# A change to a kernel

A Trainium2 kernel in raw Bass. Each change is traced through the code before it is run; then its result is given, and at the end why.

## The inputs

From the reference program:

~~~python
kernel_name = 'mk_decoder_preln_d2_seqx_r8_780c8b'
~~~

The reference program's inputs, by name, type and shape:

~~~text
x: float32 [64, 64, 128]
ctx_1024: float32 [64, 64, 128]
mask_Bx1x1xS2_ff0: float32 [64, 1, 1, 64]
L0_attn_W_qkv: float32 [128, 384]
L0_attn_b_qkv: float32 [384]
L0_attn_W_out: float32 [128, 128]
L0_attn_b_out: float32 [128]
L0_attn_w_sur: float32 [128]
L0_attn_b_sur: float32 []
L0_attn_threshold: float32 []
L0_xattn_tgt_bias: float32 [1, 1, 64, 64]
L0_xattn_src_wq: float32 [128, 128]
L0_xattn_src_bq: float32 [128]
L0_xattn_src_wk: float32 [128, 128]
L0_xattn_src_bk: float32 [128]
L0_xattn_src_wv: float32 [128, 128]
L0_xattn_src_bv: float32 [128]
L0_xattn_src_wo: float32 [128, 128]
L0_xattn_src_bo: float32 [128]
L0_xattn_tgt_wq: float32 [128, 128]
L0_xattn_tgt_bq: float32 [128]
L0_xattn_tgt_wk: float32 [128, 128]
L0_xattn_tgt_bk: float32 [128]
L0_xattn_tgt_wv: float32 [128, 128]
L0_xattn_tgt_bv: float32 [128]
L0_xattn_tgt_wo: float32 [128, 128]
L0_xattn_tgt_bo: float32 [128]
L0_xattn_lstm_w: float32 [384, 512]
L0_xattn_lstm_b: float32 [512]
L0_xattn_ffn_w1: float32 [128, 512]
L0_xattn_ffn_b1: float32 [512]
L0_xattn_ffn_w2: float32 [512, 128]
L0_xattn_ffn_b2: float32 [128]
L0_ffn_w_red: float32 [128, 16]
L0_ffn_wg: float32 [8, 16]
L0_ffn_W1: float32 [8, 128, 256]
L0_ffn_b1: float32 [8, 256]
L0_ffn_W2: float32 [8, 256, 128]
L0_ffn_b2: float32 [8, 128]
L1_attn_wq: float32 [128, 1024]
L1_attn_wk: float32 [128, 1024]
L1_attn_wv: float32 [128, 1024]
L1_attn_wo: float32 [1024, 128]
L1_attn_W1: float32 [16, 64, 64]
L1_attn_b1: float32 [16, 1, 64]
L1_attn_theta: float32 [16, 64, 1]
L1_attn_theta_bias: float32 [16, 1, 1]
L1_attn_alpha: float32 [64]
L1_attn_gamma: float32 [16, 1, 64]
L1_attn_beta: float32 [16, 1, 64]
L1_xattn_w1: float32 [128, 512]
L1_xattn_b1: float32 [512]
L1_xattn_w2: float32 [512, 128]
L1_xattn_b2: float32 [128]
L1_xattn_g1: float32 [128]
L1_xattn_beta1: float32 [128]
L1_xattn_g2: float32 [128]
L1_xattn_beta2: float32 [128]
L1_xattn_g3: float32 [128]
L1_xattn_beta3: float32 [128]
L1_ffn_gate_W: float32 [128, 8]
L1_ffn_W1: float32 [8, 128, 256]
L1_ffn_b1: float32 [8, 256]
L1_ffn_W2: float32 [8, 256, 128]
L1_ffn_b2: float32 [8, 128]
~~~

## The kernel

This version passes the check below. Parts that the changes do not touch are left out, as marked.

~~~python
from contextlib import ExitStack
import numpy as np
import concourse.bass as bass
from concourse import mybir
F32 = mybir.dt.float32
BF16 = mybir.dt.bfloat16
ACT = mybir.ActivationFunctionType
ALU = mybir.AluOpType
AX_X = mybir.AxisListType.X
P = 128
C = 128
SEQ = 64
BATCH = 64
TOKENS = SEQ * BATCH
TILES = TOKENS // P
GT = 4
GB = 2 * GT
GN = GT * P
GROUPS = TILES // GT
# ... lines 20 to 24 left out
BUFFERS = 3
# ... lines 26 to 30 left out
HID = 512
HC = HID // P
E = 8
EH = 256
EC = EH // P
RED = 16
TD = 64
TW = H * TD
LN_TURN = {"ln1": 0, "ln2": 1, "ln3": 0, "ln4": 1, "ln5": 0, "g1": 1, "g2": 2, "g3": 3, "ln6": 4}
NEG = -1e30
LN_AND_EXP = "natural_log_exp_and_others"
# ... lines 42 to 58 left out
        self.nc, self.I, self.out, self.sb, self.tiles, self.pair, self.bank = nc, I, out, sb, tiles, pair, bank
        self.x_all, self.gate0, self.gates123, self.arena, self.ident = x_all, gate0, gates123, arena, ident
        self.eps5, self.eps6, self.one, self.x_cur, self.ctx_cur, self.x_norm = eps5, eps6, one, x_cur, ctx_cur, x_norm
        self.lstm_wh, self.ln_vector, self.ln_scalar = lstm_wh, ln_vector, ln_scalar
        self.transpose_tiles, self.four_banks = transpose_tiles, four_banks
def bcast(ap, axis, count):
    a = ap.unsqueeze(axis)
    shape = list(a.shape)
    shape[axis] = count
    return a.broadcast_to(shape)
def finish_phase(nc, signals):
    for run in signals.runs():
        nc.multi_engine_barrier(list(nc.engines), sems_to_clear=run)
# ... lines 72 to 74 left out
def _build(nc, I, out, whole):
# ... lines 76 to 81 left out
    def bank(i):
        return pair[i // 2][:, (i % 2) * 512:(i % 2) * 512 + 512]
    x_all = sb("x_all", [P, TILES, C])
    gate0 = sb("gate0", [P, TOKENS])
    ident = sb("ident", [P, P])
    eps5 = sb("eps5", [P, 1])
    eps6 = sb("eps6", [P, 1])
    x_cur = sb("x_cur", [P, GT, C])
    ctx_cur = sb("ctx_cur", [P, GT, C])
    x_norm = sb("x_norm", [P, GT, C])
# ... lines 92 to 98 left out
    def ln_vector(e, S, tag, src, dst, affine=None):
# ... lines 100 to 115 left out
    def ln_scalar(e, S, tag):
        n = LN_TURN[tag]
        e.wait_ge(S["ln_moments"], GT * (n + 1))
        nc.scalar.activation(ln_logvar[:, :], ln_moments[:, :, 1], ACT.Ln, bias=eps5[:, 0:1])\
            .then_inc(S["ln_logvar"], 1)
        e.wait_ge(S["ln_logvar"], n + 1)
        nc.scalar.activation(ln_rstd[:, :], ln_logvar[:, :], ACT.Exp, scale=-0.5).then_inc(S["ln_rstd"], 1)
    def transpose_tiles(e, S, ready, ready_count, src, dst_bank, done):
        for t in range(GT):
            e.wait_ge(S[ready], ready_count(t))
            nc.tensor.transpose(dst_bank[:, t * P:(t + 1) * P], src[:, t, :], ident[:, :]).then_inc(S[done], 1)
# ... lines 127 to 140 left out
def phase_a(m, stack):
    four_banks = m.four_banks
    nc, I, tiles, pair, bank, ident = m.nc, m.I, m.tiles, m.pair, m.bank, m.ident
    x_all, gate0, gates123, x_cur, ctx_cur, x_norm = m.x_all, m.gate0, m.gates123, m.x_cur, m.ctx_cur, m.x_norm
    eps5, eps6, one, lstm_wh = m.eps5, m.eps6, m.one, m.lstm_wh
    ln_vector, ln_scalar, transpose_tiles = m.ln_vector, m.ln_scalar, m.transpose_tiles
# ... lines 147 to 166 left out
    xT = sb("xT", [P, GB, 2, SEQ])
# ... lines 168 to 191 left out
    with ExitStack() as sems:
        S = Signals(nc, sems)
# ... lines 194 to 218 left out
        with nc.Block() as block:
            @block.sync
            def _(sp):
                for dst, src in loads:
                    sp.dma_start(dst, src).then_inc(S["inputs_loaded"], 16)
                sp.wait_ge(S["inputs_loaded"], 16 * len(loads))
            @block.vector
            def _(dve):
# ... lines 227 to 248 left out
            def _(pool):
                nc.gpsimd.memset(ident[:, :], 0.0).then_inc(S["ident_cleared"], 1)
# ... lines 251 to 281 left out
    def turn_tensor(e, S, tag, u):
        e.wait_ge(S[f"{tag}_prob"], u + 1)
        for half in range(2):
            if u >= 1:
                e.wait_ge(S[f"{tag}_PT_act" if half == 0 else f"{tag}_PT_dve"], u)
            for p in range(4 * half, 4 * half + 4):
                tr = nc.tensor.transpose(pair[2][:, p * P:(p + 1) * P], score[:, u % BUFFERS, 2 * p:2 * p + 2, :],
                                         ident[:, :])
            tr.then_inc(S[f"{tag}_turned"], 1)
# ... lines 291 to 398 left out
    def back_vector(e, S, tag, u, kind, t):
# ... lines 400 to 407 left out
        nc.vector.tensor_tensor(o_tm[kind][:, t, :].rearrange("q (p two d) -> q p two d", two=2, d=D),
                                O[:, :, 0:2 * D].rearrange("q p (two d) -> q p two d", two=2),
                                bcast(row_rec[:, :, :], 3, D), ALU.mult).then_inc(S[f"{tag}_normed"], 1)
# ... lines 411 to 458 left out
    def context_tensor(pe, S):
        pe.wait_ge(S["ctx_loaded"], 16)
        pe.wait_ge(S["lor_V"], 2)
        for t in range(GT):
            tr = nc.tensor.transpose(bank(7)[:, t * P:(t + 1) * P], ctx_cur[:, t, :], ident[:, :])
        tr.then_inc(S["ctx_turned"], 1)
    def mapped_tensor(pe, S, side):
# ... lines 466 to 470 left out
        for t in range(GT):
            tr = nc.tensor.transpose(bank(7)[:, t * P:(t + 1) * P], mapped[:, t, side, :], ident[:, :])
        tr.then_inc(S["mapped_turned"], 1)
    def twice_scalar(dst, b):
        return nc.scalar.activation(dst, bcast(bank(b).rearrange("c (b s) -> c b s", b=GB), 2, 2), ACT.Copy)
    def ln1_turned_scalar(act, S):
        act.wait_ge(S["ln1_turned"], GT)
        nc.scalar.activation(x_once[:, :], bank(7), ACT.Copy).then_inc(S["ln1_T"], 1)
# ... lines 479 to 491 left out
    def mapped_q_scalar(act, S):
        act.wait_ge(S["mapped_turned"], 1)
        nc.scalar.activation(heads["lor"][0][:, :], bank(7), ACT.Copy).then_inc(S["lor_qT"], 1)
# ... lines 495 to 557 left out
    def mha_turn_tensor(pe, S, n, k):
        pe.wait_ge(S["mha_normed"], n_m)
        for t in range(GT):
            tr = nc.tensor.transpose(bank(6 + n)[:, t * P:(t + 1) * P], o_tm[k][:, t, :], ident[:, :])
        tr.then_inc(S["mha_o_turned"], 1)
# ... lines 563 to 574 left out
    def mha_turned_scalar(act, S, n, k):
        act.wait_ge(S["mha_o_turned"], n + 1)
        nc.scalar.activation(oT[k][:, :], bank(6 + n), ACT.Copy).then_inc(S["mha_oT"], 1)
# ... lines 578 to 585 left out
    def first_stage(S, ahead, behind):
        has_ahead, has_behind = ahead is not None, behind is not None
        with nc.Block() as block:
            @block.sync
            def _(sp):
                if has_ahead:
                    sp.dma_start(ctx_cur[:, :, :], tiles(I["ctx_1024"])[:, bass.ds(ahead * GT, GT), :])\
                        .then_inc(S["ctx_loaded"], 16)
                    if has_behind:
                        sp.wait_ge(S["mha_score_read"], GT)
                    for half in range(2):
                        sp.dma_start(src_cur[half * SEQ:(half + 1) * SEQ, :, :],
                                     masks[half][bass.ds(ahead * GT, GT), :].partition_broadcast(SEQ))\
                            .then_inc(S["mask_loaded"], 16)
                    sp.wait_ge(S["ctx_loaded"], 16)
                    sp.wait_ge(S["mask_loaded"], 32)
            @block.tensor
            def _(pe):
# ... lines 604 to 617 left out
                        transpose_tiles(pe, S, "ln_unit", lambda t: GT * LN_TURN["ln1"] + t + 1, x_norm, bank(7), "ln1_turned")
# ... lines 619 to 641 left out
                if has_ahead:
                    pe.wait_ge(S["lor_normed"], n_l)
                    for t in range(GT):
                        tr = nc.tensor.transpose(bank(7)[:, t * P:(t + 1) * P], o_tm["lor"][:, t, :], ident[:, :])
                    tr.then_inc(S["lor_o_turned"], 1)
# ... lines 647 to 657 left out
                    transpose_tiles(pe, S, "ln_unit", lambda t: GT * LN_TURN["ln2"] + t + 1, x_norm, bank(7), "ln2_turned")
# ... lines 659 to 668 left out
            def _(act):
# ... lines 670 to 699 left out
                if has_ahead:
                    act.wait_ge(S["lor_o_turned"], 1)
                    nc.scalar.activation(oT["src"][:, :], bank(7), ACT.Copy).then_inc(S["lor_oT"], 1)
# ... lines 703 to 708 left out
                    twice_scalar(xT[:, :, :, :], 7).then_inc(S["ln2_T"], 1)
# ... lines 710 to 714 left out
            def _(dve):
                for k in steps("mha"):
# ... lines 717 to 724 left out
                    if has_ahead and k == -2:
                        nc.vector.tensor_copy(x_cur[:, :, :], x_all[:, bass.ds(ahead * GT, GT), :])\
                            .then_inc(S["x_cur"], 1)
                        dve.wait_ge(S["x_cur"], 1)
# ... lines 729 to 743 left out
                if has_ahead:
                    dve.wait_ge(S["lor_y"], 1)
                    x_flat = x_cur[:, :, :].rearrange("q t c -> q (t c)")
                    nc.vector.tensor_tensor(x_flat, x_flat, bank(6), ALU.add).then_inc(S["lor_added"], 1)
# ... lines 748 to 762 left out
            def _(pool):
                for k in steps("mha"):
                    if has_behind:
                        step_gpsimd(pool, S, "mha", k)
                    if has_ahead and k == 2:
                        pool.wait_ge(S["lor_qk_sb"], GT)
                        nc.gpsimd.tensor_tensor(sq, qk[:, :, 0:2 * C], qk[:, :, 0:2 * C], ALU.mult)\
                            .then_inc(S["sq"], 1)
                for k in steps("lor"):
                    if has_ahead:
                        step_gpsimd(pool, S, "lor", k)
        finish_phase(nc, S)
    with ExitStack() as sems:
        S = Signals(nc, sems)
# ... lines 777 to 781 left out
def phase_b(m, stack):
    nc, I, bank, gate0, gates123, lstm_wh = m.nc, m.I, m.bank, m.gate0, m.gates123, m.lstm_wh
# ... lines 784 to 824 left out
    with ExitStack() as mem:
# ... lines 826 to 833 left out
        with ExitStack() as sems:
            S = Signals(nc, sems)
            with nc.Block() as block:
                @block.vector
                def _(dve):
                    for tag in ("moe0", "moe1"):
                        nc.vector.memset(w[tag + "_b2"][:, :], 0.0).then_inc(S["cleared"], 1)
                    nc.vector.memset(h[:, :], 0.0).then_inc(S["cleared"], 1)
                    nc.vector.memset(c[:, :], 0.0).then_inc(S["cleared"], 1)
# ... lines 843 to 847 left out
        def lstm_steps(S, first, with_loads):
            with nc.Block() as block:
                @block.tensor
                def _(pe):
# ... lines 852 to 878 left out
                def _(dve):
# ... lines 880 to 896 left out
                def _(act):
                    nc.scalar.preload_act_table(ACT.Sigmoid)
                    for k in range(LSTM_UNROLL):
                        act.wait_ge(S["gates"], 3 * k + 1)
                        nc.scalar.activation(cand[:, :], part_bank(0, k)[:, 0:BATCH], ACT.Tanh)\
                            .then_inc(S["cand"], 1)
                        act.wait_ge(S["gates"], 3 * k + 2)
                        nc.scalar.activation(sig[:, 0:2, :], part_bank(1, k)[:, 0:2 * BATCH].rearrange(
                            "c (j b) -> c j b", j=2), ACT.Sigmoid).then_inc(S["sig"], 1)
                        act.wait_ge(S["gates"], 3 * k + 3)
                        nc.scalar.activation(sig[:, 2, :], part_bank(2, k)[:, 0:BATCH], ACT.Sigmoid)\
                            .then_inc(S["sig_out"], 1)
                        act.wait_ge(S["c"], k + 1)
                        nc.scalar.activation(c_tanh[:, :], c[:, :], ACT.Tanh).then_inc(S["c_tanh"], 1)
                @block.gpsimd
                def _(pool):
                    for k in range(LSTM_UNROLL):
                        step = first + k
                        pool.wait_ge(S["h"], k + 1)
                        nc.gpsimd.tensor_copy(at0[:, :, bass.ds(step, 1)].rearrange("c b s -> c (b s)"), h[:, :])\
                            .then_inc(S["h_stored"], 1)
                if with_loads:
                    @block.sync
                    def _(sp):
                        for dst, src in loads:
                            sp.dma_start(dst, src).then_inc(arriving["weights_loaded"], 16)
# ... lines 923 to 928 left out
        with nc.Block() as block:
            @block.sync
            def _(sp):
                sp.wait_ge(arriving["weights_loaded"], 16 * len(loads))
# ... lines 933 to 941 left out
def prepare_c(m, w):
    nc, pair, bank, ident = m.nc, m.pair, m.bank, m.ident
    with ExitStack() as mem, ExitStack() as sems:
        S = Signals(nc, sems)
# ... lines 946 to 955 left out
        part = sb("bf16_part", [P, 2, TW], BF16)
# ... lines 957 to 961 left out
        with nc.Block() as block:
            @block.tensor
            def _(pe):
                for p in range(PAIRS):
                    tr = nc.tensor.transpose(pair[0][:, p * P:(p + 1) * P], w["fw_k"][:, p * P:(p + 1) * P], ident[:, :])
                tr.then_inc(S["wk_turned"], 1)
                for p in range(PAIRS):
                    tr = nc.tensor.transpose(pair[1][:, p * P:(p + 1) * P], w["fw_q"][:, p * P:(p + 1) * P], ident[:, :])
                tr.then_inc(S["wq_turned"], 1)
# ... lines 971 to 997 left out
            def _(act):
# ... lines 999 to 1009 left out
                nc.scalar.activation(w["fw_lr"][:, :].rearrange("q (p two) -> q two p", two=2),
                                     m.four_banks[:, 0:2, 0:PAIRS], ACT.Copy).then_inc(S["wk_theta_sb"], 1)
# ... lines 1012 to 1018 left out
            def _(dve):
                nc.vector.tensor_copy(be_mat, bcast(w["fw_be_col"][:, :], 2, P)).then_inc(S["be_mat"], 1)
# ... lines 1021 to 1055 left out
                for n, (name, ready) in enumerate((("fw_b", "b_less"), ("fw_gbe", "gbe"))):
# ... lines 1057 to 1059 left out
                    for k in range(PARTS):
                        nc.vector.tensor_copy(part[:, n, :], left).then_inc(S[f"{name}_parts"], 1)
# ... lines 1062 to 1082 left out
            def _(pool):
# ... lines 1084 to 1090 left out
                for e in range(E):
                    nc.gpsimd.memset(w["rank"][:, e:e + 1], float(E - e))
# ... lines 1093 to 1095 left out
                for k in range(PARTS):
                    if k >= 1:
                        pool.wait_ge(S["sel_made"], k)
                    nc.gpsimd.affine_select(out=sel[:, :, :], in_=sel[:, :, :], compare_op=ALU.not_equal, fill=1.0,
                                            base=-32 * k, pattern=[[-1, E], [0, P]], channel_multiplier=1)\
# ... lines 1101 to 1103 left out
                nc.gpsimd.tensor_copy(w["ident_bf16"][:, :], ident[:, :])
# ... lines 1105 to 1112 left out
        finish_phase(nc, S)
def phase_c(m, w):
    nc, I, tiles, pair, bank, ident, arena = m.nc, m.I, m.tiles, m.pair, m.bank, m.ident, m.arena
    x_all, gate0, x_cur, ctx_cur, x_norm = m.x_all, m.gate0, m.x_cur, m.ctx_cur, m.x_norm
    ln_vector, ln_scalar, transpose_tiles = m.ln_vector, m.ln_scalar, m.transpose_tiles
# ... lines 1118 to 1124 stand in the diff
    cw_rest = m.sb("cw_rest", [P, 2, GT, E], m.stack_c)
    cw_parts = w["cw_parts"]
    cwT_parts = m.sb("cwT_parts", [PART_ROWS, GN], m.stack_c, BF16)
    redT = part(3072, GN)
    cw = part(3584, 10 * GT * E).rearrange("q (k t e) -> q k t e", k=10, t=GT)
    cw_s = part(3904, 10 * GT).rearrange("q (k t) -> q k t", k=10)
# ... lines 1131 to 1136 stand in the diff
    zq = m.sb("fw_zq_sb", [P, TW], m.stack_c)
    sqq = m.sb("fw_sqq", [P, TW], m.stack_c)
    small = m.sb("fw_small", [P, 12, H], m.stack_c)
    eta = m.sb("fw_eta", [P, GT, H], m.stack_c)
    in_tiles = lambda ap: ap.rearrange("q (t c) -> q t c", t=GT)
    y = in_tiles(part(4096, GN))
    att = in_tiles(part(4608, GN))
    attT = part(5120, GN)
    ctxT = part(5632, GN)
    yT2 = part(6144, GN)
    att_s = part(6656, 4 * GT).rearrange("q (k t) -> q k t", k=4)
    xhid = part(7168, HC * GN).rearrange("k (c n) -> k c n", c=HC)
    x_front = in_tiles(part(9216, GN))
    att_out = in_tiles(part(9728, GN))
    frontT = part(10240, GN)
    result = in_tiles(part(10752, GN))
    by_head = lambda ap: ap.rearrange("q (h d) -> q h d", h=H)
    def lnT_scalar(act, S, tag, dst=None, b=7):
        act.wait_ge(S[f"{tag}_turned"], GT)
        nc.scalar.activation(xT[:, :] if dst is None else dst, bank(b), ACT.Copy).then_inc(S[f"{tag}_T"], 1)
    def hidden_tensor(pe, S, tag, src, chunks, banks):
        for c in chunks:
            if c >= len(banks):
                pe.wait_ge(S[f"{tag}_hid"], c - len(banks) + 1)
            nc.tensor.matmul(bank(banks[c % len(banks)]), w[tag + "_w1"][:, c * P:(c + 1) * P], src,
                             start=True, stop=True).then_inc(S[f"{tag}_pre"], 1)
    def dense_out_tensor(pe, S, tag, out_bank):
        for c in range(HC):
            pe.wait_ge(S[f"{tag}_hid"], c + 1)
            mm = nc.tensor.matmul(bank(out_bank), w[tag + "_w2"][:, c, :], hid_of[tag][:, c, :],
                                  start=(c == 0), stop=(c == HC - 1))
        mm.then_inc(S[f"{tag}_y"], 1)
    def dense_hidden_scalar(act, S, tag, c, banks):
        act.wait_ge(S[f"{tag}_pre"], c + 1)
        nc.scalar.activation(hid_of[tag][:, c, :], bank(banks[c % len(banks)]), ACT.Relu,
                             bias=w[tag + "_b1"][:, c:c + 1]).then_inc(S[f"{tag}_hid"], 1)
    def dense_sum_scalar(act, S, tag, out_bank):
        act.wait_ge(S[f"{tag}_y"], 1)
        nc.scalar.activation(yT_of[tag], bank(out_bank), ACT.Identity, bias=w[tag + "_b2"][:, 0:1])\
            .then_inc(S[f"{tag}_yT"], 1)
    def back_tensor(pe, S, tag, src, b):
        pe.wait_ge(S[f"{tag}_yT"], 1)
        for t in range(GT):
# ... lines 1180 to 1186 stand in the diff
    def weights_feature_major(S, tag):
        for t in range(GT):
            mm = nc.tensor.matmul(bank(4)[0:PART_ROWS, t * P:(t + 1) * P], cw_parts[:, t, :, :], w["ident_bf16"][:, :],
                                  start=True, stop=True)
        mm.then_inc(S[f"{tag}_cw_turned"], 1)
    def expert_biases_tensor(pe, S, tag):
        pe.wait_ge(S[f"{tag}_cwT"], 2)
        nc.tensor.matmul(bank(4), w[tag + "_b2"][:, :], cwT, start=True, stop=False)
    def expert_in_tensor(pe, S, tag, e):
        if e >= 2:
            pe.wait_ge(S[f"{tag}_scaled"], EC * (e - 1))
        nc.tensor.matmul(bank(2 + e % 2), w["sel"][:, e, :], cwT_parts[:, :], start=True, stop=True)\
            .then_inc(S[f"{tag}_cw_rows"], 1)
        for c in range(EC):
            i = EC * e + c
            if e >= 1:
                pe.wait_ge(S[f"{tag}_act"], i - 1)
            nc.tensor.matmul(bank(i % 2), w[tag + "_w1"][:, e, c * P:(c + 1) * P], xT[:, :],
                             start=True, stop=True).then_inc(S[f"{tag}_pre"], 1)
    def expert_out_tensor(pe, S, tag, e):
        for c in range(EC):
            i = EC * e + c
            pe.wait_ge(S[f"{tag}_scaled"], i + 1)
            nc.tensor.matmul(bank(4), w[tag + "_w2"][:, i, :], exp_hid[:, e % 2, c, :],
                             start=False, stop=(i == E * EC - 1)).then_inc(S[f"{tag}_used"], 1)
    def weights_scalar(act, S, tag):
        act.wait_ge(S[f"{tag}_cw_turned"], 1)
        nc.scalar.activation(cwT_parts[:, :], bank(4)[0:PART_ROWS, :], ACT.Copy).then_inc(S[f"{tag}_cwT"], 1)
        nc.scalar.activation(cwT, bank(4)[0:PART_ROWS, :], ACT.Copy).then_inc(S[f"{tag}_cwT"], 1)
    def expert_scalar(act, S, tag, e, func):
        for c in range(EC):
            i = EC * e + c
            act.wait_ge(S[f"{tag}_pre"], i + 1)
            if e >= 2:
                act.wait_ge(S[f"{tag}_used"], i - 3)
            nc.scalar.activation(exp_hid[:, e % 2, c, :], bank(i % 2), func, bias=w[tag + "_b1"][:, e, c:c + 1])\
                .then_inc(S[f"{tag}_act"], 1)
    def experts_sum_scalar(act, S, tag):
        act.wait_ge(S[f"{tag}_used"], E * EC)
        nc.scalar.activation(yT, bank(4), ACT.Copy).then_inc(S[f"{tag}_yT"], 1)
    def expert_vector(dve, S, tag, e):
        dve.wait_ge(S[f"{tag}_cw_rows"], e + 1)
        for c in range(EC):
            dve.wait_ge(S[f"{tag}_act"], EC * e + c + 1)
            nc.vector.tensor_tensor(exp_hid[:, e % 2, c, :], exp_hid[:, e % 2, c, :], bank(2 + e % 2), ALU.mult)\
                .then_inc(S[f"{tag}_scaled"], 1)
    def split_weights_vector(dve, S, tag):
        left = cw[:, 0]
        for k in range(PARTS):
            nc.vector.tensor_copy(cw_parts[:, :, k, 0:E], left).then_inc(S[f"{tag}_cw"], 1)
            if k < PARTS - 1:
                dve.wait_ge(S[f"{tag}_cw"], k + 1)
                nc.vector.tensor_tensor(cw_rest[:, k], left, cw_parts[:, :, k, 0:E], ALU.subtract)\
                    .then_inc(S[f"{tag}_cw_rest"], 1)
                dve.wait_ge(S[f"{tag}_cw_rest"], k + 1)
                left = cw_rest[:, k]
    def first_of_max(dve, S, tag, values, top, tmp, key, hot, n0):
        nc.vector.tensor_reduce(top, values, AX_X, ALU.max).then_inc(S[f"{tag}_sel"], 1)
        dve.wait_ge(S[f"{tag}_sel"], n0 + 1)
        nc.vector.tensor_tensor(tmp, values, bcast(top, 2, E), ALU.is_equal).then_inc(S[f"{tag}_sel"], 1)
        dve.wait_ge(S[f"{tag}_sel"], n0 + 2)
        nc.vector.tensor_tensor(tmp, tmp, bcast(w["rank"][:, :], 1, GT), ALU.mult).then_inc(S[f"{tag}_sel"], 1)
# ... lines 1249 to 1251 left out
        nc.vector.tensor_tensor(hot, tmp, bcast(key, 2, E), ALU.is_equal).then_inc(S[f"{tag}_sel"], 1)
        dve.wait_ge(S[f"{tag}_sel"], n0 + 5)
    def two_choices_vector(dve, S):
# ... lines 1255 to 1259 left out
        nc.vector.tensor_tensor(cw[:, 8], cw[:, 3], cw[:, 7], ALU.add).then_inc(S["choose"], 1)
        dve.wait_ge(S["choose"], 1)
        nc.vector.tensor_tensor(cw[:, 8], cw[:, 8], cw[:, 5], ALU.mult).then_inc(S["choose"], 1)
# ... lines 1263 to 1266 left out
        nc.vector.tensor_reduce(cw_s[:, 6], cw[:, 8], AX_X, ALU.add).then_inc(S["choose"], 1)
        dve.wait_ge(S["choose"], 4)
        nc.vector.tensor_scalar(cw_s[:, 7], cw_s[:, 6], 1e-8, None, ALU.add).then_inc(S["choose"], 1)
        dve.wait_ge(S["choose"], 5)
        nc.vector.reciprocal(cw_s[:, 8], cw_s[:, 7]).then_inc(S["choose"], 1)
# ... lines 1272 to 1276 left out
    def gate_exps_vector(dve, S, tag, b):
        dve.wait_ge(S[f"{tag}_logits"], 1)
        nc.vector.tensor_copy(cw[:, 1], bank(b)[:, 0:GT * E].rearrange("q (t e) -> q t e", t=GT))\
            .then_inc(S[f"{tag}_logits_sb"], 1)
        dve.wait_ge(S[f"{tag}_logits_sb"], 1)
        first_of_max(dve, S, tag, cw[:, 1], cw_s[:, 0], cw[:, 2], cw_s[:, 1], cw[:, 3], 0)
        nc.vector.tensor_tensor(cw[:, 4], cw[:, 1], bcast(cw_s[:, 0], 2, E), ALU.subtract)\
            .then_inc(S[f"{tag}_less_max"], 1)
        dve.wait_ge(S[f"{tag}_exp"], 1)
        nc.vector.tensor_reduce(cw_s[:, 2], cw[:, 5], AX_X, ALU.add).then_inc(S[f"{tag}_gate"], 1)
        dve.wait_ge(S[f"{tag}_gate"], 1)
        nc.vector.reciprocal(cw_s[:, 3], cw_s[:, 2]).then_inc(S[f"{tag}_gate"], 1)
        dve.wait_ge(S[f"{tag}_gate"], 2)
    def gate_exps_scalar(act, S, tag):
        act.wait_ge(S[f"{tag}_less_max"], 1)
        nc.scalar.activation(cw[:, 5], cw[:, 4], ACT.Exp).then_inc(S[f"{tag}_exp"], 1)
# ... lines 1293 to 1297 left out
    def attend_turn_tensor(pe, S, tag, b):
        pe.wait_ge(S[f"{tag}_prob"], 1)
        for t in range(GT):
            tr = nc.tensor.transpose(bank(b)[:, t * P:(t + 1) * P], att[:, t, :], ident[:, :])
        tr.then_inc(S[f"{tag}_turned"], 1)
# ... lines 1303 to 1311 left out
    def attend_turned_scalar(act, S, tag, b):
        act.wait_ge(S[f"{tag}_turned"], 1)
        nc.scalar.activation(attT, bank(b), ACT.Copy).then_inc(S[f"{tag}_probT"], 1)
    def attend_shift_vector(dve, S, tag, mask, b):
        dve.wait_ge(S[f"{tag}_score"], 1)
        nc.vector.scalar_tensor_tensor(out=att, in0=in_tiles(bank(b)), scalar=INV_SQRT_C,
                                       in1=bcast(w[mask][:, :], 1, GT), op0=ALU.mult, op1=ALU.add)\
# ... lines 1319 to 1322 left out
        nc.vector.tensor_tensor(att, att, bcast(att_s[:, 0], 2, P), ALU.subtract).then_inc(S[f"{tag}_less_max"], 1)
# ... lines 1324 to 1328 left out
    def attend_out_vector(dve, S, tag, b):
        dve.wait_ge(S[f"{tag}_rec"], 1)
        dve.wait_ge(S[f"{tag}_pv"], 1)
        nc.vector.tensor_tensor(att_out, in_tiles(bank(b)), bcast(att_s[:, 2], 2, C), ALU.mult)\
            .then_inc(S[f"{tag}_out"], 1)
# ... lines 1334 to 1340 stand in the diff
                                  start=True, stop=True)
        mm.then_inc(S["fw_lr"], 1)
        def head_pairs():
            for j in range(2 * PAIRS):
                p, side = divmod(j, 2)
# ... lines 1346 to 1349 left out
                nc.tensor.matmul(bank(4 + j % 4), w["fw_q" if side == 0 else "fw_k"][:, p * P:(p + 1) * P], xT[:, :],
# ... lines 1351 to 1360 left out
        for t in range(-1, GT + 1):
            new, old = t + 1, t - 1
            if new < GT:
                x_tile = xT[:, new * P:(new + 1) * P]
                if new >= 1:
                    pe.wait_ge(S["fw_unit"], new)
                with_row(pair[0], x_tile, w["fw_z"], w["fw_b_rows"], True).then_inc(S["fw_z"], 1)
                if new >= 1:
                    pe.wait_ge(S["fw_gxh"], new)
                with_row(pair[1], x_tile, w["fw_t"], w["fw_gbe_rows"], True).then_inc(S["fw_t"], 1)
            if old >= 0:
                pe.wait_ge(S["fw_unit2"], old + 1)
                pe.wait_ge(S["fw_A"], min(t + 1, GT))
                for p in range(PAIRS):
                    tr = nc.tensor.transpose(pair[2][:, p * P:(p + 1) * P], zq[:, p * P:(p + 1) * P], ident[:, :])
                tr.then_inc(S["fw_turned"], 1)
            if t == -1:
# ... lines 1378 to 1389 stand in the diff
                for p in range(PAIRS):
                    mm = nc.tensor.matmul(bank(4)[:, 0:C], fw_qT[:, p, last], w["fw_go"][:, p, :], start=False,
                                          stop=(p == PAIRS - 1))
                mm.then_inc(S["fw_y"], 1)
            if 0 <= t < GT:
                pe.wait_ge(S["fw_A"], t + 1)
                pe.wait_ge(S["fw_step"], t + 1)
                for b in range(2):
                    rows = slice(b * SEQ, (b + 1) * SEQ)
                    for h in range(H):
                        mm = nc.tensor.matmul(pair[3][rows, h * TD:(h + 1) * TD], SA[rows, h, :],
# ... lines 1401 to 1406 stand in the diff
                done = slice(0, t * P)
                nc.tensor.matmul(bank(0)[:, done], w["fw_qo"][:, :], xT[:, done], start=True, stop=False)
                for p in range(PAIRS):
                    mm = nc.tensor.matmul(bank(0)[:, done], w["fw_go"][:, p, :], fw_qT[:, p, done], start=False,
                                          stop=(p == PAIRS - 1))
                mm.then_inc(S["fw_y_before"], 1)
            if new < GT:
                if old >= 0:
                    pe.wait_ge(S["fw_turned_act"], old + 1)
                elif new >= 1:
                    pe.wait_ge(S["fw_A"], new)
                for b in range(2):
                    for h in range(H):
                        rows, cols = slice(TD * (h % 2), TD * (h % 2) + TD), slice((2 * new + b) * SEQ, (2 * new + b + 1) * SEQ)
                        mm = nc.tensor.matmul(bank(4 + h % 2)[b * SEQ:(b + 1) * SEQ, (h // 2) * SEQ:(h // 2 + 1) * SEQ],
# ... lines 1422 to 1428 stand in the diff
            act.wait_ge(S[f"{tag}_log"], count)
            nc.scalar.activation(dst, log, ACT.Exp, scale=-0.5).then_inc(S[f"{tag}_rstd"], 1)
        for t in range(-1, GT + 1):
            new, old = t + 1, t - 1
            if old >= 0:
                act.wait_ge(S["fw_zq"], old + 1)
                if old >= 1:
                    act.wait_ge(S["fw_var2"], old)
                nc.scalar.activation(sqq[:, :], pair[3][:, :], ACT.Square).then_inc(S["fw_sqq"], 1)
            if 0 <= t < GT:
                act.wait_ge(S["fw_kq"], t + 1)
                if t >= 1:
                    act.wait_ge(S["fw_zq"], t)
# ... lines 1442 to 1449 stand in the diff
                    act.wait_ge(S["fw_var"], new)
                nc.scalar.activation(z_sq, pair[0][:, :], ACT.Square).then_inc(S["fw_sqr"], 1)
            if t == -1:
# ... lines 1453 to 1464 stand in the diff
                for p in range(PAIRS):
                    act.wait_ge(S["fw_heads"], 2 * p + 1)
                    nc.scalar.activation(fw_qT[:, p, :], bank(4 + (2 * p) % 4), ACT.Copy).then_inc(S["fw_heads_act"], 1)
    def fast_vector(dve, S):
# ... lines 1469 to 1473 left out
        nc.vector.tensor_tensor(eta[:, :, :], bank(7)[:, 0:GT * H].rearrange("q (t h) -> q t h", t=GT),
                                bcast(w["fw_theta_b"][:, :], 1, GT), ALU.add).then_inc(S["fw_lr_in"], 1)
# ... lines 1476 to 1483 left out
        for t in range(-1, GT + 1):
            new, old = t + 1, t - 1
            if 0 <= t < GT:
                dve.wait_ge(S["fw_t"], t + 1)
                dve.wait_ge(S["fw_gx"], t + 1)
                nc.vector.tensor_tensor(grad, grad, pair[1][:, :], ALU.add).then_inc(S["fw_gxh"], 1)
                if t == 0:
                    keys(2)
            if old >= 0:
                dve.wait_ge(S["fw_sqq"], old + 1)
                nc.vector.tensor_reduce(small[:, 3, :], by_head(sqq[:, :]), AX_X, ALU.add).then_inc(S["fw_var2"], 1)
            if 0 <= t < GT:
                dve.wait_ge(S["fw_gxh"], t + 1)
# ... lines 1497 to 1499 left out
            if old >= 0:
                dve.wait_ge(S["fw2_rstd"], old + 1)
                if old >= 1:
                    dve.wait_ge(S["fw_turned"], old)
                nc.vector.tensor_tensor(by_head(zq[:, :]), by_head(pair[3]), bcast(small[:, 5, :], 2, TD), ALU.mult)\
                    .then_inc(S["fw_unit2"], 1)
            if 0 <= t < GT:
# ... lines 1507 to 1527 left out
                nc.vector.tensor_tensor(by_head(grad), by_head(grad), bcast(small[:, 8, :], 2, TD), ALU.mult)\
# ... lines 1529 to 1531 left out
            if new < GT:
                dve.wait_ge(S["fw_sqr"], new + 1)
                nc.vector.tensor_reduce(small[:, 0, :], by_head(z_sq), AX_X, ALU.add).then_inc(S["fw_var"], 1)
            if new < GT:
                dve.wait_ge(S["fw1_rstd"], new + 1)
                nc.vector.tensor_tensor(by_head(unit), by_head(pair[0]), bcast(small[:, 2, :], 2, TD), ALU.mult)\
# ... lines 1538 to 1541 left out
        before = slice(0, GT - 1)
        nc.vector.tensor_tensor(x_cur[:, before, :], x_cur[:, before, :],
# ... lines 1544 to 1546 left out
        nc.vector.tensor_tensor(x_cur[:, GT - 1, :], x_cur[:, GT - 1, :], bank(4)[:, 0:C], ALU.add)\
            .then_inc(S["fw_x"], 1)
        dve.wait_ge(S["fw_x"], 2)
        nc.vector.tensor_tensor(x_cur[:, :, :], x_cur[:, :, :], bcast(w["fw_beo"][:, :], 1, GT), ALU.add)\
            .then_inc(S["fw_added"], 1)
        dve.wait_ge(S["fw_added"], 1)
    def fast_gpsimd(pool, S):
        for t in range(GT):
            pool.wait_ge(S["fw_unit"], t + 1)
            if t >= 1:
                pool.wait_ge(S["fw_zq"], t)
            nc.gpsimd.tensor_tensor(grad, unit, w["fw_g2"][:, :], ALU.mult).then_inc(S["fw_gx"], 1)
            pool.wait_ge(S["fw_gxh"], t + 1)
            nc.gpsimd.tensor_tensor(sqr, grad, unit, ALU.mult).then_inc(S["fw_p"], 1)
# ... lines 1561 to 1640 stand in the diff
            def _(sp):
                if front is not None:
                    sp.dma_start(ctx_cur[:, :, :], tiles(I["ctx_1024"])[:, bass.ds(front * GT, GT), :])\
                        .then_inc(S["ctx_loaded"], 16)
                if back is not None:
                    sp.wait_ge(S["result"], 1)
                    sp.dma_start(tiles(m.out)[:, bass.ds(back * GT, GT), :], result).then_inc(S["stored"], 16)
                    sp.wait_ge(S["stored"], 16)
                if front is not None:
                    sp.wait_ge(S["ctx_loaded"], 16)
            @block.tensor
            def _(pe):
                def expert_in(e):
                    if back is not None:
                        expert_in_tensor(pe, S, "moe1", e)
                def expert_out(e):
                    if back is not None:
                        expert_out_tensor(pe, S, "moe1", e)
                ahead = front is not None
                if back is not None:
                    weights_feature_major(S, "moe1")
                if ahead:
                    transpose_tiles(pe, S, "ln_unit", lambda t: GT * LN_TURN["ln5"] + t + 1, y, bank(7), "ln5_turned")
                    pe.wait_ge(S["ctx_loaded"], 16)
                    for t in range(GT):
                        tr = nc.tensor.transpose(bank(6)[:, t * P:(t + 1) * P], ctx_cur[:, t, :], ident[:, :])
                    tr.then_inc(S["ctx_turned"], 1)
                if back is not None:
                    expert_biases_tensor(pe, S, "moe1")
# ... lines 1670 to 1705 left out
                    hidden_tensor(pe, S, "hid1", frontT, range(2), (5, 7))
                expert_out(7)
                if ahead:
                    hidden_tensor(pe, S, "hid1", frontT, range(2, HC), (5, 7))
# ... lines 1710 to 1712 left out
                    dense_out_tensor(pe, S, "hid1", 6)
                    back_tensor(pe, S, "hid1", yT2, 7)
                    transpose_tiles(pe, S, "ln_unit", lambda t: GT * LN_TURN["ln6"] + t + 1, x_norm, bank(5), "ln6_turned")
# ... lines 1716 to 1721 left out
            def _(act):
# ... lines 1723 to 1729 left out
                if ahead:
# ... lines 1731 to 1733 left out
                    nc.scalar.activation(ctxT, bank(6), ACT.Copy).then_inc(S["ctx_T"], 1)
# ... lines 1735 to 1771 left out
            def _(dve):
# ... lines 1773 to 1776 left out
                if ahead:
                    nc.vector.tensor_copy(x_front, x_all[:, bass.ds(front * GT, GT), :]).then_inc(S["x_front"], 1)
                    dve.wait_ge(S["x_front"], 1)
                    ln_vector(dve, S, "ln5", x_front, y)
                    dve.wait_ge(S["ln_unit"], GT * (LN_TURN["ln5"] + 1))
# ... lines 1782 to 1805 left out
                if back is not None:
# ... lines 1807 to 1810 left out
                    nc.vector.tensor_tensor(result, result, x_norm[:, :, :], ALU.add).then_inc(S["result"], 1)
                if ahead:
# ... lines 1813 to 1818 left out
                    nc.vector.tensor_tensor(x_cur[:, :, :], x_front, y, ALU.add).then_inc(S["x5"], 1)
# ... lines 1820 to 1824 left out
        S = Signals(nc, sems)
# ... lines 1826 to 1850 left out
~~~

## The check

Each version is built for the chip and then run in the instruction-level simulator with its race detector on. The run must end, and the outputs must be finite and agree with the reference within bounds. A version can fail by a data race, a semaphore race, a deadlock, NaN or inf, wrong values, a read of memory that it has not written, or a refusal by the build. The simulator fills memory that was never written with NaN and refuses most reads of bytes that still belong to an earlier tile.

## Change 1, to the kernel above

~~~diff
--- before.py
+++ after.py
@@ -1118,7 +1118,8 @@
     x_flat = x_cur[:, :, :].rearrange("q t c -> q (t c)")
     def part(at, n):
         return arena[:, at:at + n]
-    hid = part(0, HC * GN).rearrange("k (c n) -> k c n", c=HC)
+    hid = part(4096, HC * GN).rearrange("k (c n) -> k c n", c=HC)
+    dense_yT = part(4096 + HC * GN, GN)
     yT = part(2048, GN)
     exp_hid = part(0, 2 * EC * GN).rearrange("k (u c n) -> k u c n", u=2, c=EC)
     cwT = part(2560, GN)[0:PART_ROWS]
@@ -1131,6 +1132,7 @@
     fw_qT = part(0, PAIRS * GN).rearrange("r (p n) -> r p n", p=PAIRS)
     fw_kT = part(4096, PAIRS * GN).rearrange("r (p n) -> r p n", p=PAIRS)
     z_sq, sqr, unit, grad = (part(8192 + 1024 * n, 1024) for n in range(4))
+    done_T = z_sq[:, 0:(GT - 1) * P]
     xT = m.sb("c_xT", [P, GN], m.stack_c)
     h_cur = m.sb("h_cur", [P, GN], m.stack_c)
     SA = m.sb("fw_A", [P, H, SEQ], m.stack_c)
@@ -1180,7 +1182,7 @@
             tr = nc.tensor.transpose(bank(b)[:, t * P:(t + 1) * P], src[:, t * P:(t + 1) * P], ident[:, :])
         tr.then_inc(S[f"{tag}_back"], 1)
     hid_of = {"hid0": hid, "hid1": xhid}
-    yT_of = {"hid0": yT, "hid1": yT2}
+    yT_of = {"hid0": dense_yT, "hid1": yT2}
     def turn_weights_tensor(pe, S, tag):
         pe.wait_ge(S[f"{tag}_cw"], PARTS)
         weights_feature_major(S, tag)
@@ -1334,7 +1336,7 @@
         dve.wait_ge(S[f"{tag}_out"], 1)
         nc.vector.tensor_tensor(y, y, att_out, ALU.add).then_inc(S[f"{tag}_added"], 1)
         dve.wait_ge(S[f"{tag}_added"], 1)
-    def fast_tensor(pe, S):
+    def fast_tensor(pe, S, beside):
         pe.wait_ge(S["ln4_T"], 1)
         for t in range(GT):
             mm = nc.tensor.matmul(bank(7)[:, t * H:(t + 1) * H], xT[:, t * P:(t + 1) * P], w["fw_lr"][:, :],
@@ -1378,12 +1380,18 @@
                 head_pairs()
             if 0 <= t < GT:
                 with_row(pair[3], xT[:, t * P:(t + 1) * P], w["fw_zq"], w["fw_b_rows"], False)
+            if t == GT and beside:
+                pe.wait_ge(S["h_cur"], 1)
+                pe.wait_ge(S["fw_gxh"], GT)
+                hidden_tensor(pe, S, "hid0", h_cur[:, :], range(HC), (2, 3))
             if t == GT:
                 pe.wait_ge(S["fw_yT"], 1)
                 pe.wait_ge(S["fw_unit"], GT)
                 for n in range(GT - 1):
-                    tr = nc.tensor.transpose(bank(1)[:, n * P:(n + 1) * P], h_cur[:, n * P:(n + 1) * P], ident[:, :])
+                    tr = nc.tensor.transpose(bank(1)[:, n * P:(n + 1) * P], done_T[:, n * P:(n + 1) * P], ident[:, :])
                 tr.then_inc(S["fw_back"], 1)
+                if beside:
+                    dense_out_tensor(pe, S, "hid0", 0)
                 pe.wait_ge(S["fw_turned_act"], GT)
                 last = slice(old * P, GT * P)
                 nc.tensor.matmul(bank(4)[:, 0:C], xT[:, last], w["fw_qo"][:, :], start=True, stop=False)
@@ -1401,6 +1409,8 @@
                                               grad[rows, h * TD:(h + 1) * TD], start=False,
                                               stop=(b == 1 and h in (H // 2 - 1, H - 1)), skip_group_check=True)
                 mm.then_inc(S["fw_zq"], 1)
+                if beside:
+                    back_tensor(pe, S, "hid0", dense_yT, 2)
             if t == GT - 1:
                 pe.wait_ge(S["fw_turned_act"], t)
                 pe.wait_ge(S["fw_unit"], GT)
@@ -1422,7 +1432,7 @@
                                               fw_kT[rows, h // 2, cols], fw_qT[rows, h // 2, cols],
                                               start=True, stop=True)
                 mm.then_inc(S["fw_kq"], 1)
-    def fast_scalar(act, S):
+    def fast_scalar(act, S, beside):
         def rstd(src, log, dst, ready, count, tag):
             act.wait_ge(S[ready], count)
             nc.scalar.activation(log, src, ACT.Ln, bias=m.eps6[:, 0:1], scale=1.0 / TD).then_inc(S[f"{tag}_log"], 1)
@@ -1442,8 +1452,18 @@
                 nc.scalar.activation(SA[:, :, :].rearrange("k (p two) q -> k two p q", two=2),
                                      pair[2].rearrange("k (two p q) -> k two p q", two=2, p=PAIRS), ACT.Identity,
                                      bias=m.one[:, 0:1]).then_inc(S["fw_A"], 1)
+            if t == GT:
+                act.wait_ge(S["fw_y_before"], 1)
+                act.wait_ge(S["fw_var"], GT)
+                nc.scalar.activation(done_T, bank(0)[:, 0:old * P], ACT.Copy).then_inc(S["fw_yT"], 1)
+                if beside:
+                    for c in range(2):
+                        dense_hidden_scalar(act, S, "hid0", c, (2, 3))
             if old >= 0:
                 rstd(small[:, 3, :], small[:, 4, :], small[:, 5, :], "fw_var2", old + 1, "fw2")
+            if t == GT and beside:
+                for c in range(2, HC):
+                    dense_hidden_scalar(act, S, "hid0", c, (2, 3))
             if new < GT:
                 act.wait_ge(S["fw_z"], new + 1)
                 if new >= 1:
@@ -1453,12 +1473,11 @@
                 act.wait_ge(S["fw_lr_in"], 1)
                 nc.scalar.activation(eta[:, :, :], eta[:, :, :], ACT.Exp, scale=-1.0).then_inc(S["fw_lr_e"], 1)
             if old >= 0:
-                if t == GT:
-                    act.wait_ge(S["fw_y_before"], 1)
-                    nc.scalar.activation(h_cur[:, 0:old * P], bank(0)[:, 0:old * P], ACT.Copy).then_inc(S["fw_yT"], 1)
                 act.wait_ge(S["fw_turned"], old + 1)
                 nc.scalar.activation(fw_qT[:, :, old * P:(old + 1) * P], pair[2].rearrange("r (p q) -> r p q", p=PAIRS),
                                      ACT.Copy).then_inc(S["fw_turned_act"], 1)
+                if t == GT and beside:
+                    dense_sum_scalar(act, S, "hid0", 0)
             if new < GT:
                 rstd(small[:, 0, :], small[:, 1, :], small[:, 2, :], "fw_var", new + 1, "fw1")
             if t == -1:
@@ -1561,80 +1580,92 @@
             pool.wait_ge(S["fw_means"], t + 1)
             nc.gpsimd.tensor_tensor(by_head(sqr), by_head(unit), bcast(small[:, 7, :], 2, TD), ALU.mult)\
                 .then_inc(S["fw_u"], 1)
+    def middle_stage(S, group, following):
+        with nc.Block() as block:
+            @block.tensor
+            def _(pe):
+                transpose_tiles(pe, S, "ln_unit", lambda t: GT * LN_TURN["ln3"] + t + 1, x_norm, bank(7), "ln3_turned")
+                pe.wait_ge(S["ln3_T"], 1)
+                nc.tensor.matmul(bank(0)[0:RED, :], w["w_red"][:, :], xT[:, :], start=True, stop=True)\
+                    .then_inc(S["red"], 1)
+                pe.wait_ge(S["redT"], 1)
+                for t in range(GT):
+                    mm = nc.tensor.matmul(bank(1)[:, t * E:(t + 1) * E], redT[0:RED, t * P:(t + 1) * P],
+                                          w["wg_nT"][:, :], start=True, stop=True)
+                mm.then_inc(S["moe0_logits"], 1)
+                turn_weights_tensor(pe, S, "moe0")
+                expert_biases_tensor(pe, S, "moe0")
+                for e in range(E + 1):
+                    if e < E:
+                        expert_in_tensor(pe, S, "moe0", e)
+                    if e >= 1:
+                        expert_out_tensor(pe, S, "moe0", e - 1)
+                back_tensor(pe, S, "moe0", yT, 5)
+                transpose_tiles(pe, S, "ln_unit", lambda t: GT * LN_TURN["ln4"] + t + 1, x_norm, bank(7), "ln4_turned")
+                fast_tensor(pe, S, following is not None)
+            @block.scalar
+            def _(act):
+                nc.scalar.preload_act_table_set(LN_AND_EXP)
+                ln_scalar(act, S, "ln3")
+                lnT_scalar(act, S, "ln3")
+                act.wait_ge(S["red"], 1)
+                nc.scalar.activation(redT[0:RED, :], bank(0)[0:RED, :], ACT.Copy).then_inc(S["redT"], 1)
+                gate_exps_scalar(act, S, "moe0")
+                weights_scalar(act, S, "moe0")
+                for e in range(E):
+                    expert_scalar(act, S, "moe0", e, ACT.Gelu)
+                experts_sum_scalar(act, S, "moe0")
+                nc.scalar.preload_act_table_set(LN_AND_EXP)
+                ln_scalar(act, S, "ln4")
+                lnT_scalar(act, S, "ln4")
+                fast_scalar(act, S, following is not None)
+            @block.vector
+            def _(dve):
+                nc.vector.tensor_copy(x_cur[:, :, :], x_all[:, bass.ds(group * GT, GT), :]).then_inc(S["x_cur"], 1)
+                dve.wait_ge(S["x_cur"], 1)
+                nc.vector.tensor_tensor(x_flat, x_flat, bank(2), ALU.add).then_inc(S["dense_added"], 1)
+                dve.wait_ge(S["dense_added"], 1)
+                ln_vector(dve, S, "ln3", x_cur, x_norm)
+                gate_exps_vector(dve, S, "moe0", 1)
+                nc.vector.tensor_tensor(cw[:, 0], cw[:, 3], bcast(cw_s[:, 3], 2, E), ALU.mult)\
+                    .then_inc(S["moe0_choice"], 1)
+                dve.wait_ge(S["moe0_choice"], 1)
+                split_weights_vector(dve, S, "moe0")
+                for e in range(E):
+                    expert_vector(dve, S, "moe0", e)
+                dve.wait_ge(S["moe0_back"], 1)
+                nc.vector.tensor_tensor(x_flat, x_flat, bank(5), ALU.add).then_inc(S["moe0_added"], 1)
+                dve.wait_ge(S["moe0_added"], 1)
+                ln_vector(dve, S, "ln4", x_cur, x_norm)
+                fast_vector(dve, S)
+                nc.vector.tensor_copy(x_all[:, bass.ds(group * GT, GT), :], x_cur[:, :, :])
+            @block.gpsimd
+            def _(pool):
+                if following is not None:
+                    nc.gpsimd.tensor_copy(h_cur[:, :], gate0[:, bass.ds(following * GN, GN)]).then_inc(S["h_cur"], 1)
+                fast_gpsimd(pool, S)
+        finish_phase(nc, S)
     with ExitStack() as sems:
         S = Signals(nc, sems)
-        with nc.Fori(0, GROUPS) as g:
-            with nc.Block() as block:
-                @block.tensor
-                def _(pe):
-                    pe.wait_ge(S["h_cur"], 1)
-                    hidden_tensor(pe, S, "hid0", h_cur[:, :], range(HC), (0, 1, 2, 3))
-                    dense_out_tensor(pe, S, "hid0", 4)
-                    back_tensor(pe, S, "hid0", yT, 5)
-                    transpose_tiles(pe, S, "ln_unit", lambda t: GT * LN_TURN["ln3"] + t + 1, x_norm, bank(7), "ln3_turned")
-                    pe.wait_ge(S["ln3_T"], 1)
-                    nc.tensor.matmul(bank(0)[0:RED, :], w["w_red"][:, :], xT[:, :], start=True, stop=True)\
-                        .then_inc(S["red"], 1)
-                    pe.wait_ge(S["redT"], 1)
-                    for t in range(GT):
-                        mm = nc.tensor.matmul(bank(1)[:, t * E:(t + 1) * E], redT[0:RED, t * P:(t + 1) * P],
-                                              w["wg_nT"][:, :], start=True, stop=True)
-                    mm.then_inc(S["moe0_logits"], 1)
-                    turn_weights_tensor(pe, S, "moe0")
-                    expert_biases_tensor(pe, S, "moe0")
-                    for e in range(E + 1):
-                        if e < E:
-                            expert_in_tensor(pe, S, "moe0", e)
-                        if e >= 1:
-                            expert_out_tensor(pe, S, "moe0", e - 1)
-                    back_tensor(pe, S, "moe0", yT, 5)
-                    transpose_tiles(pe, S, "ln_unit", lambda t: GT * LN_TURN["ln4"] + t + 1, x_norm, bank(7), "ln4_turned")
-                    fast_tensor(pe, S)
-                @block.scalar
-                def _(act):
-                    nc.scalar.preload_act_table_set(LN_AND_EXP)
-                    for c in range(HC):
-                        dense_hidden_scalar(act, S, "hid0", c, (0, 1, 2, 3))
-                    dense_sum_scalar(act, S, "hid0", 4)
-                    ln_scalar(act, S, "ln3")
-                    lnT_scalar(act, S, "ln3")
-                    act.wait_ge(S["red"], 1)
-                    nc.scalar.activation(redT[0:RED, :], bank(0)[0:RED, :], ACT.Copy).then_inc(S["redT"], 1)
-                    gate_exps_scalar(act, S, "moe0")
-                    weights_scalar(act, S, "moe0")
-                    for e in range(E):
-                        expert_scalar(act, S, "moe0", e, ACT.Gelu)
-                    experts_sum_scalar(act, S, "moe0")
-                    nc.scalar.preload_act_table_set(LN_AND_EXP)
-                    ln_scalar(act, S, "ln4")
-                    lnT_scalar(act, S, "ln4")
-                    fast_scalar(act, S)
-                @block.vector
-                def _(dve):
-                    nc.vector.tensor_copy(x_cur[:, :, :], x_all[:, bass.ds(g * GT, GT), :]).then_inc(S["x_cur"], 1)
-                    dve.wait_ge(S["x_cur"], 1)
-                    dve.wait_ge(S["hid0_back"], 1)
-                    nc.vector.tensor_tensor(x_flat, x_flat, bank(5), ALU.add).then_inc(S["hid0_added"], 1)
-                    dve.wait_ge(S["hid0_added"], 1)
-                    ln_vector(dve, S, "ln3", x_cur, x_norm)
-                    gate_exps_vector(dve, S, "moe0", 1)
-                    nc.vector.tensor_tensor(cw[:, 0], cw[:, 3], bcast(cw_s[:, 3], 2, E), ALU.mult)\
-                        .then_inc(S["moe0_choice"], 1)
-                    dve.wait_ge(S["moe0_choice"], 1)
-                    split_weights_vector(dve, S, "moe0")
-                    for e in range(E):
-                        expert_vector(dve, S, "moe0", e)
-                    dve.wait_ge(S["moe0_back"], 1)
-                    nc.vector.tensor_tensor(x_flat, x_flat, bank(5), ALU.add).then_inc(S["moe0_added"], 1)
-                    dve.wait_ge(S["moe0_added"], 1)
-                    ln_vector(dve, S, "ln4", x_cur, x_norm)
-                    fast_vector(dve, S)
-                    nc.vector.tensor_copy(x_all[:, bass.ds(g * GT, GT), :], x_cur[:, :, :])
-                @block.gpsimd
-                def _(pool):
-                    nc.gpsimd.tensor_copy(h_cur[:, :], gate0[:, bass.ds(g * GN, GN)]).then_inc(S["h_cur"], 1)
-                    fast_gpsimd(pool, S)
-            finish_phase(nc, S)
+        with nc.Block() as block:
+            @block.tensor
+            def _(pe):
+                pe.wait_ge(S["h_cur"], 1)
+                hidden_tensor(pe, S, "hid0", h_cur[:, :], range(HC), (0, 1, 3, 4))
+                dense_out_tensor(pe, S, "hid0", 5)
+                back_tensor(pe, S, "hid0", dense_yT, 2)
+            @block.scalar
+            def _(act):
+                for c in range(HC):
+                    dense_hidden_scalar(act, S, "hid0", c, (0, 1, 3, 4))
+                dense_sum_scalar(act, S, "hid0", 5)
+            @block.gpsimd
+            def _(pool):
+                nc.gpsimd.tensor_copy(h_cur[:, :], gate0[:, 0:GN]).then_inc(S["h_cur"], 1)
+        finish_phase(nc, S)
+        with nc.Fori(0, GROUPS - 1) as g:
+            middle_stage(S, g, g + 1)
+        middle_stage(S, GROUPS - 1, None)
     def second_stage(S, front, back):
         with nc.Block() as block:
             @block.sync
~~~

### Trace

**Step 1. The diff, hunk by hunk.**
- Arena: `hid` moves from 0 to 4096 (4·512 columns, 4096..6144). New `dense_yT` covers 6144..6656.
- New `done_T = z_sq[:, 0:384]`, arena 8192..8576.
- `yT_of["hid0"]` becomes `dense_yT`.
- `fast_tensor` takes `beside`. At t == GT it adds waits on `h_cur` and `fw_gxh`, then `hidden_tensor` into banks 2, 3. The three transposes into bank 1 read `done_T`, and `dense_out_tensor` goes into bank 0.
- After `mm.then_inc(S["fw_zq"], 1)` it adds `if beside: back_tensor(pe, S, "hid0", dense_yT, 2)`.
- `fast_scalar` takes `beside`. At t == GT the `done_T` copy comes before `rstd(... "fw2")`, followed by hidden chunks 0, 1. Chunks 2, 3 follow that rstd. `dense_sum_scalar` follows the `fw_turned_act` copy.
- The loop body becomes `middle_stage(S, group, following)`. A prologue computes group 0's dense part into bank 2, the Fori covers GROUPS − 1 groups, and a last call passes None.

**Step 2. Sizes and the arena.** The parts `z_sq, sqr, unit, grad` are 1024 wide and zq is TW wide, so H = 16 and PAIRS = 8. `fw_qT` is 0..4096 and `fw_kT` is 4096..8192. Does the new `hid` overwrite live keys? The last key read is the PE's kq matmul with new = 3, at t = 2. ACT passes `act.wait_ge(S["fw_kq"], t + 1)` with value 4 at t = 3 before it can write `hid` at t = 4. That wait closes the question for both `hid` and `dense_yT`.

**Step 3. `done_T` over `z_sq`.** The last reader of `z_sq` is the DVE reduce that increments `fw_var` to 4. The new `act.wait_ge(S["fw_var"], GT)` precedes the copy. The PE transposes wait on `fw_yT`. This overlap is ordered.

**Step 4. Prologue and its bank 2 result.** h_cur is copied by Pool, hidden chunks use banks 0, 1, 3, 4, the sum uses bank 5, and the back transpose writes bank 2. `finish_phase` follows with a barrier and a clear of the signals. In `middle_stage` the DVE reads `bank(2)` first thing. PE first writes bank 2 in `expert_in_tensor` for e = 0, after `pe.wait_ge(S["moe0_cw"], PARTS)`, and those increments follow `dense_added` on DVE. The handover into group 0 is sound. The clear also means that `hid0_yT`, which the prologue raised to 1, starts at 0 in the middle stage.

**Step 5. Where does the new `back_tensor` sit?** The surrounding lines are:

`if 0 <= t < GT:` / `pe.wait_ge(S["fw_A"], t + 1)` / `pe.wait_ge(S["fw_step"], t + 1)` / loops / `mm.then_inc(S["fw_zq"], 1)` / `if beside:` / `back_tensor(...)`.

`if beside:` has the same indentation as `mm.then_inc(S["fw_zq"], 1)`, so it lies inside `if 0 <= t < GT`. It is therefore issued at t = 0, 1, 2, 3, and not at t = 4.

The first line of `back_tensor` is `pe.wait_ge(S[f"{tag}_yT"], 1)`, that is, hid0_yT ≥ 1. Who raises it within this stage? Only `dense_sum_scalar`, whose last line increments `{tag}_yT`. In `fast_scalar` it runs under `if t == GT and beside`, at t = 4.

**Step 6. Run by hand, group 0, following = g + 1, so beside is True.**
- t = −1: PE issues z, t, the head pairs and kq for new = 0. No new code is active.
- t = 0: PE issues z and t for new = 1, the zq row part, then the SA matmuls, and fw_zq becomes 1. Then PE waits for hid0_yT ≥ 1, and the value is 0. The kq matmuls for new = 1, which would raise `fw_kq` to 2, stand later in PE's stream.
- ACT at t = 1: `act.wait_ge(S["fw_zq"], 1)` passes and the square runs. Then `act.wait_ge(S["fw_kq"], 2)` is reached, and fw_kq is 1 because PE is stopped.
- ACT cannot reach t = 4, so `dense_sum_scalar` never issues and hid0_yT stays 0.

Could some other increment save it? The prologue's was cleared by `finish_phase` (step 4). No other printed line of the middle stage raises hid0_yT. The cycle is PE waiting on ACT's t = 4 work and ACT waiting on PE's kq for new = 1. It does not depend on timing.

**Step 7. Correctness of the t == GT order, apart from step 6.** PE at t = 4 first runs `pe.wait_ge(S["fw_unit2"], old + 1)`, value 4, and only afterwards `hidden_tensor`. DVE raises fw_unit2 to 4 after `dve.wait_ge(S["fw2_rstd"], 4)`. ACT's fourth fw2 rstd stands after `for c in range(2): dense_hidden_scalar(...)`, whose first line waits for hid0_pre ≥ 1, which is PE's hidden chunk 0. This gives ACT → PE → DVE → ACT, a second cycle that would stop the stage even if the first were absent.

**Step 8. Remaining places.** Banks 2, 3 at t = 4: `pe.wait_ge(S["fw_gxh"], GT)` follows DVE's last read of pair[1], so that is ordered. Bank 0 for `dense_out_tensor`: PE has waited on `fw_yT`, ACT's read of bank 0, and on `fw_unit` GT, DVE's read of pair[0]. That is ordered too. h_cur is written by Pool at the stage's start, after the barrier, and nothing else in the stage writes it now. The lines after `fw_back` on DVE are partly left out and are not judged. The last stage has beside False and skips the new waits, but it is never reached.

**Step 9. Weighing.** Before the stall, group 0 runs the expert part and the first fast step with ordered accesses, and no race or unwritten read shows in the printed lines. The first fault met is the wait on hid0_yT at t = 0 inside the `0 <= t < GT` block, certain on every schedule. The t = 4 cycle ranks behind it. The forecast is a hang in the first middle stage.

Verdict before the run: it deadlocks (chance of passing: 2 in 100).

### Result

The version deadlocked.

~~~text
DeadlockException: Deadlock detected!
simulate(): machine quiescent with 44 timeline(s) still parked — deadlock:
  core 0 I-4446: parked on SemWait { wait: SyncWait { sync_type: semaphore, id: 229, ant_name: Some("hid0_yT"), wait_mode: sem_ge_imm, wait_value: Some(1), wait_reg: None }, receive_overhead_ns: 29 }
  core 0 I-4885: parked on SemWait { wait: SyncWait { sync_type: semaphore, id: 106, ant_name: Some("fw_kq"), wait_mode: sem_ge_imm, wait_value: Some(2), wait_reg: None }, receive_overhead_ns: 4 }
  core 0 I-5134: parked on SemWait { wait: SyncWait { sync_type: semaphore, id: 165, ant_name: Some("fw2_rstd"), wait_mode: sem_ge_imm, wait_value: Some(1), wait_reg: None }, receive_overhead_ns: 7 }
[cut]
~~~

## Trying a fix

Steps 5 and 6 found it: PE parks on `hid0_yT` ≥ 1 at t = 0, ACT on `fw_kq` ≥ 2 at t = 1, and DVE on `fw2_rstd` ≥ 1. The cycle of step 7 at t = 4 needs mending too.

~~~diff
--- before.py
+++ after.py
@@ -1371,4 +1371,8 @@
                     pe.wait_ge(S["fw_gxh"], new)
                 with_row(pair[1], x_tile, w["fw_t"], w["fw_gbe_rows"], True).then_inc(S["fw_t"], 1)
+            if t == GT and beside:
+                pe.wait_ge(S["h_cur"], 1)
+                pe.wait_ge(S["fw_gxh"], GT)
+                hidden_tensor(pe, S, "hid0", h_cur[:, :], range(HC), (2, 3))
             if old >= 0:
                 pe.wait_ge(S["fw_unit2"], old + 1)
@@ -1381,8 +1385,4 @@
             if 0 <= t < GT:
                 with_row(pair[3], xT[:, t * P:(t + 1) * P], w["fw_zq"], w["fw_b_rows"], False)
-            if t == GT and beside:
-                pe.wait_ge(S["h_cur"], 1)
-                pe.wait_ge(S["fw_gxh"], GT)
-                hidden_tensor(pe, S, "hid0", h_cur[:, :], range(HC), (2, 3))
             if t == GT:
                 pe.wait_ge(S["fw_yT"], 1)
@@ -1400,4 +1400,6 @@
                                           stop=(p == PAIRS - 1))
                 mm.then_inc(S["fw_y"], 1)
+                if beside:
+                    back_tensor(pe, S, "hid0", dense_yT, 2)
             if 0 <= t < GT:
                 pe.wait_ge(S["fw_A"], t + 1)
@@ -1410,6 +1412,4 @@
                                               stop=(b == 1 and h in (H // 2 - 1, H - 1)), skip_group_check=True)
                 mm.then_inc(S["fw_zq"], 1)
-                if beside:
-                    back_tensor(pe, S, "hid0", dense_yT, 2)
             if t == GT - 1:
                 pe.wait_ge(S["fw_turned_act"], t)
~~~

The back transpose now follows `fw_y` at t = 4, when `dense_sum_scalar` can run. The hidden matmuls precede the wait on `fw_unit2`; chunks 2 and 3 need only ACT's chunks 0 and 1, which stand before its rstd, so both cycles open. `fw_gxh` still guards banks 2 and 3, and bank 2 is free again once `hid0_yT` is raised. The risk left is a race in the left-out DVE lines after `fw_back`, which looks small. Chance of passing: 88 in 100.

The patched version passed the check.

The run confirms that the patched order ends without a deadlock or race and with values in bounds; it was not run on a chip. The patch cures the fault and keeps the dense part beside the fast step. It gives up only a placement: at t = 4 the zq transposes now stand behind all four hidden chunks. No run tested the `hidden_tensor` move alone, so its need rests on step 7's reading.

## Why change 1 failed

A wait in an in-order stream must not stand ahead of work that its own increment depends on, directly or through other engines. The rule comes from the code, and it decides both cycles. Before the change the dense part ran at the head of the body, ahead of `fast_tensor` and `fast_scalar`, so none of its waits stood inside their loops.

A chip would hang too (not run): the waits form a cycle, and the Trainium skill, "Debugging Trainium Hangs", names unsatisfiable semaphore waits as a cause of hangs.

The trace in hindsight. The forecast was right. Steps 5 and 6 decided it: the indentation puts `back_tensor` at t = 0, and the cycle closes there. Step 7's second cycle is real by the printed code, though no run reached it; the patched version does not have it. Step 8 is wrong that the last stage skips the new waits: `act.wait_ge(S["fw_var"], GT)` stands under `if t == GT:` without `beside`, so the last stage takes it too. It does no harm, since DVE raises `fw_var` to 4 at t = 2. The failing run settles the stall at t = 0, but nothing of the order at t = 4. The passing run then carries the patched t = 4 order and the bank handovers of step 8 to the end, and with them the DVE lines after `fw_back` that step 8 left unjudged.

To carry over. When work is threaded into an unrolled loop, check under which trip condition each inserted wait lands, and that its increment needs nothing that stands later in the waiter's own stream.
